# A change to a kernel

A Trainium2 kernel in raw Bass. Each change is traced through the code before it is run; then its result is given, and at the end why.

## The inputs

From the reference program:

~~~python
kernel_name = 'mk_conv_attn_hybrid_d2_conv_nhwc512_r4_5d5030'
~~~

The reference program's inputs, by name, type and shape:

~~~text
x: float32 [4, 16, 16, 128]
L0_conv_ln_g: float32 [128]
L0_conv_ln_b: float32 [128]
L0_conv_wq: float32 [128, 128]
L0_conv_bq: float32 [128]
L0_conv_wv: float32 [128, 128]
L0_conv_bv: float32 [128]
L0_conv_dw_w: float32 [128, 1, 7, 7]
L0_conv_dw_b: float32 [128]
L0_conv_pw_w: float32 [2, 128, 1, 1]
L0_conv_mq_w: float32 [128, 128]
L0_conv_mq_b: float32 [128]
L0_conv_mk_w: float32 [128, 128]
L0_conv_mk_b: float32 [128]
L0_conv_mv_w: float32 [128, 128]
L0_conv_mv_b: float32 [128]
L0_conv_mo_w: float32 [128, 128]
L0_conv_mo_b: float32 [128]
L0_conv_mlp_w: float32 [128, 128]
L0_conv_mlp_b: float32 [128]
L1_attn_w_qkv: float32 [384, 128]
L1_attn_w_proj: float32 [128, 128]
L1_attn_b_proj: float32 [128]
L1_ffn_Wq: float32 [512, 128]
L1_ffn_bq: float32 [512]
L1_ffn_ln_g: float32 [64]
L1_ffn_ln_b: float32 [64]
L1_ffn_keys0: float32 [64, 32]
L1_ffn_keys1: float32 [64, 32]
L1_ffn_expert_down: float32 [4096, 128]
L1_ffn_expert_up: float32 [4096, 128]
~~~

## The kernel

This version passes the check below. Parts that the changes do not touch are left out, as marked.

~~~python
from contextlib import ExitStack
import concourse.bass as bass
from concourse import mybir
ALU = mybir.AluOpType
ACT = mybir.ActivationFunctionType
X = mybir.AxisListType.X
F32 = mybir.dt.float32
F16 = mybir.dt.float16
BF16 = mybir.dt.bfloat16
U16 = mybir.dt.uint16
P = 128
B = 4
SIDE = 16
C = 128
NT = 2
N = NT * P
H = 8
DH = C // H
# ... lines 19 to 23 left out
TOP = 16
NK = 64
QD = 64
E = 128
# ... lines 28 to 31 left out
LO = 4
HI = E // LO
CONV_DVE = 4
FOLDED = 4
FILL = 2
# ... lines 37 to 53 stand in the diff
FRONT_JOBS = {
    "A1a": ["qimg", "qT"], "A1b": ["qhT"],
    "A2d": ["offs"],
    "A3a": ["WT"], "A3b": ["interp"], "A3c": ["vT"],
    "A4": ["kh", "vh"],
    "F5a": ["S0_0", "S0_1"], "F5c": ["P0_0", "P0_1"],
    "F6a": ["O0"], "F6b": ["aT"], "F6c": ["msa"],
    "F7a": ["zT"], "F7b": ["mlp"],
    "F8a": ["tT"], "F8b": ["k1", "q1"], "F8c": ["v1"],
# ... lines 63 to 65 left out
    "F10a": ["P1_0", "P1_1", "P1_2", "P1_3"], "F10b": ["P1_4", "P1_5", "P1_6", "P1_7"],
    "F11a": ["O1"], "F11t": ["OT"], "F11b": ["a1T"], "F11c": ["proj"],
    "F12": ["fT"],
}
EXPERT_JOBS = {
    "NS": ["keys"],
    "N0a": ["Q0"], "N0h": ["Q1"],
    "N0b": ["qsT0"], "N0c": ["S2_00", "S2_01"], "N0d": ["qsT1"], "N0e": ["S2_10", "S2_11"], "N0f": ["norm0"], "N0g": ["norm1"],
    "N3a": ["wT", "eT"], "N3h": ["wT1", "eT1"],
    "N4": ["I"],
    "N5a": ["G0"], "N5b": ["G1"],
    "N6a": ["Y"], "N6b": ["YT"],
}
ORDERS = {
    "tensor": """A1a.0 A1b.0 A2d.0 A3a.0 A3b.0 A3c.0 A4.0 F5a.0 A1a.1 A1b.1 F5c.0 F6a.0 W.0 NS.0 F6b.0 F6c.0 F7a.0 F7b.0
        F8a.0 W.1 W.2 F8b.0 F9b.0 F9a.0 A2d.1 F9c.0 A3a.1 A3b.1 A3c.1 A4.1 W.3 W.4 F9d.0 F8c.0 F10a.0 F10b.0
        F11a.0 W.5 F11t.0 F5a.1 F11b.0 F11c.0 A1a.2 F5c.1 F12.0 N0a.0 F6a.1 N0h.0 F6b.1 N0b.0 F6c.1 N0c.0 N0f.0
        N0d.0 F7a.1 F7b.1 N0e.0 F8a.1 F8b.1 N0g.0 F9b.1 F9a.1 A1b.2 F9c.1 A2d.2 F8c.1 A3a.2 F9d.1 A3b.2 A3c.2
        F10a.1 F10b.1 F11a.1 A4.2 W.6 W.7 F11t.1 F5a.2 F11b.1 F11c.1 N3a.0 N4.0 F5c.2 F12.1 N0a.1 N0h.1 W.8
        F6a.2 A1a.3 W.9 F6b.2 N0b.1 F6c.2 N0c.1 N0d.1 N0f.1 N5a.0 F7a.2 N0e.1 F7b.2 N5b.0 F8a.2 F8b.2 A2d.3
        F9b.2 F9a.2 F9c.2 N0g.1 F8c.2 N6a.0 A1b.3 F9d.2 A3a.3 F10a.2 A3b.3 F10b.2 A3c.3 F11a.2 N4.1 A4.3 F11t.2
        F5a.3 F11b.2 N6b.0 F11c.2 N3a.1 F5c.3 F12.2 N0a.2 N0h.2 F6a.3 F6b.3 N0b.2 F6c.3 N0c.2 N0f.2 N5a.1 N5b.1
        F7a.3 N0d.2 F7b.3 N0e.2 N0g.2 F8a.3 F8b.3 F9b.3 F9a.3 F9c.3 N6a.1 F9d.3 N4.2 F10a.3 F10b.3 F8c.3 F11a.3
        F11t.3 W.10 W.11 N6b.1 F11b.3 F11c.3 W.12 N3a.2 W.13 W.14 W.15 W.16 F12.3 N0a.3 N0h.3 N0b.3 N0c.3 N0f.3
        N0d.3 N0g.3 N0e.3 N5a.2 W.17 N5b.2 W.18 N4.3 N6a.2 N6b.2 N3a.3 N3h.3 N5a.3 N5b.3 N6a.3 N6b.3""".split(),
# ... lines 91 to 101 stand in the diff
        N2a.0 N0g.0 F8b.1 F9b.1 F9a.1 F9c.1 N2b.0 F9d.1 N2d.0 N2c.0 N2e.0 N2f.0 F11a.1 F5a.2 A0a.3 F11c.1 N3a.0
        N3b.0 N0a.1 F6a.2 N0h.1 N0b.1 N0d.1 F6c.2 N1_0.1 N1_1.1 N0f.1 N1_2.1 F7b.2 N2a.1 A2c.3 N5a.0 N2b.1 N5b.0
        F8b.2 F9b.2 F9a.2 F9c.2 N2c.1 N0g.1 F9d.2 N1_3.1 N2d.1 N2e.1 F11a.2 N2f.1 F5a.3 N6b.0 F11c.2 N3a.1 N0a.2
        N0h.2 A3a.1 F6a.3 N0b.2 N3b.1 A3a.2 N1_0.2 N0d.2 F6c.3 N0f.2 A3a.3 N1_1.2 N5a.1 N2a.2 N5b.1 F7b.3 N1_2.2
        F8b.3 N2b.2 N0g.2 F9b.3 F9a.3 F9c.3 N2c.2 F9d.3 N1_3.2 N2d.2 N2e.2 N2f.2 F11a.3 N6b.1 F11c.3 N3a.2 N0a.3
        N0h.3 N0b.3 N3b.2 N0d.3 N1_0.3 N1_1.3 N0f.3 N1_2.3 N1_3.3 N0g.3 N5a.2 N5b.2 N2a.3 N2d.3 N2b.3 N2c.3
        N6b.2 N2e.3 N2f.3 N3a.3 N3b.3 N3h.3 N3i.3 N5a.3 N5b.3 N6b.3""".split(),
    "gpsimd": """A2b.0 F8b.0 F8b.1 A3a.0 A0a.0 A0b.0 A2a.0 A4.0 A0a.1 A2b2.0 A2a2.0 A0b.1 NS.0 A2a.1 F8b.2 A2a2.1 F6c.0
        A2b.1 F8b.3 F7b.0 A2b2.1 A3a.1 A4.1 A0a.2 A0b.2 F11c.0 N0a.0 N0h.0 A2a.2 F6c.1 A2a2.2 A2b.2 A2b2.2 N0f.0
        F7b.1 N2a.0 N0g.0 A3a.2 N2d.0 N2c.0 A4.2 N2f.0 F11c.1 A0a.3 A0b.3 N0a.1 N0h.1 A2a.3 F6c.2 A2a2.3 A2b.3
        N0f.1 A2b2.3 F7b.2 N2a.1 A3a.3 N0g.1 N2d.1 A4.3 N2c.1 N2f.1 F11c.2 N0a.2 N0h.2 F6c.3 N0f.2 F7b.3 N2a.2
        N2c.2 N0g.2 N2d.2 N2f.2 F11c.3 N0a.3 N0h.3 N0f.3 N0g.3 N2a.3 N2d.3 N2c.3 N2f.3""".split(),
# ... lines 114 to 138 left out
VEC = {n: i for i, n in enumerate(["lng", "lnb", "bq", "bv", "dwb", "mqb", "mkb"])}
def offsets(parts):
    out, at = {}, 0
# ... lines 142 to 145 left out
def build(nc, x_in, wa_in, wb_in, ws_in, rows_in, out):
# ... lines 147 to 152 left out
    with ctx:
        def sb(name, shape, dt=F32):
            return ctx.enter_context(nc.sbuf_tensor(name, [P] + list(shape), dt))
        def sem(name):
            return ctx.enter_context(nc.semaphore(name))
# ... lines 158 to 164 left out
        def A(n):
            at, k = offA[n]
            return wa[:, at:at + k]
        def Bw(n):
            at, k = offB[n]
            return wb[:, at:at + k]
        def Sw(n):
            at, k = offS[n]
            return ws[:, at:at + k]
        def vec(n):
            at = offA["vecs"][0] + VEC[n]
# ... lines 176 to 226 left out
        selM = sb("selM", [NT * H])
        bias = sb("bias", [NT * H, 2, SEG])
        PT1 = sb("PT1", [H, 2, N])
        PT0 = sb("PT0", [4, N])
        t1 = sb("t1", [2, NT, C])
        fT = sb("fT", [2, N])
        onehot = sb("onehot", [HI * NCH * N], F16)
        OH = onehot[:, :].rearrange("p (n q v g) -> p n q v g", n=NCH * NT, q=4, v=HI)
        early = onehot[:, :].bitcast(F32)
        S = sb("S", [NT, 2 * H, NK])
        Sx = sb("Sx", [H, NK])
        queries = sb("queries", [NT, H * QD])
        sq = qn = queries
        sqT = queries[:, :, :].rearrange("p t (c n) -> p t c n", c=4)
        qsT = sb("qsT", [NT, 4, P])
        ssq = sb("ssq", [NT, 2, H])
        qrstd = sb("qrstd", [NT, H])
        nrm = sb("nrm", [NT * 2 * H])
        inv = sb("inv", [NT * 2 * H])
        vraw = sb("vraw", [NT * H, 2, TOP])
        v16 = sb("v16", [NT * H, 2, TOP])
# ... lines 248 to 259 stand in the diff
        we = weights[:, 0:2 * NT * H * CELLS].rearrange("p (a g c) -> p a g c", a=2, g=NT * H)
        R = weights[:, :].bitcast(F16).rearrange("p (s l n) -> p s l n", s=2, l=LO)
        masked = sb("masked", [2 * NT * H * CELLS])
# ... lines 263 to 269 stand in the diff
        YTs = W2[:, :, :].rearrange("p s n -> p (s n)")[:, 0:2 * N].bitcast(F32)
        outs = eT[:, 0, :].bitcast(F32).rearrange("p (t c) -> p t c", t=NT)
        kss = sb("kss", [3, 4])
        wmean = sb("wmean", [2, H])
        WqC = Bw("Wq")
        rpart = onehot[:, 0:NR].bitcast(BF16)
# ... lines 276 to 283 left out
        def row3(n):
            at, k = offR[n]
            return rows3[0:3, at:at + k]
# ... lines 287 to 316 left out
        qvar_ready = sem("qvar_ready")
        qrstd_ready = sem("qrstd_ready")
        sqT_ready = sem("sqT_ready")
        inv_ready = sem("inv_ready")
# ... lines 321 to 332 stand in the diff
        out_stored = sem("out_stored")
        dve_chain = sem("dve_chain")
        act_chain = sem("act_chain")
        pool_chain = sem("pool_chain")
        def full(eng, job, b):
            k, n = jobs[job, b]
            eng.wait_ge(bank_full[k], n)
            return psum[k]
        def freed(ins, job, b):
            ins.then_inc(bank_free[jobs[job, b][0]], 1)
        def read_out(eng, job, b):
            k, n = jobs[job, b]
            eng.wait_ge(bank_free[k], n)
        def chained(eng, semaphore):
            count = [0]
            def link(ins):
                count[0] += 1
                ins.then_inc(semaphore, 1)
                eng.wait_ge(semaphore, count[0])
# ... lines 352 to 361 left out
        def conv_rows(eng, first, last):
            dw = A("dw").rearrange("p (a b) -> p a b", a=KS)
            tv = taps[:, :, :].rearrange("p (a b) (y x) -> p y x a b", a=KS, y=G8)
            for ky in range(first, last):
                for kx in range(0, KS, 2):
                    n = min(2, KS - kx)
                    q = qpad[:, ky:ky + 15:2, kx:kx + 16].rearrange("p y (x r) -> p y x r", r=2)[:, :, :, 0:n]
                    ins = eng.tensor_tensor(tv[:, :, :, ky, kx:kx + n], q,
                                            dw[:, ky, kx:kx + n].unsqueeze(1).unsqueeze(1).broadcast_to(
                                                [P, G8, G8, n]), ALU.mult)
            return ins
        def sampling_weights(eng, unit, link, b):
            n = slice(0, NP_)
            read_out(eng, "offs", b)
            link(unit.tensor_tensor(crd[n, 0, :], tanh_[n, :], A("refs")[n, :], ALU.add))
            link(unit.tensor_scalar(crd[n, 1, :], crd[n, 0, :], 1.0, 4.0, ALU.add, ALU.mult))
            link(unit.tensor_scalar(crd[n, 2, :], crd[n, 1, :], 1.0, 0.5 * (SIDE - 1), ALU.add, ALU.mult))
            link(unit.tensor_tensor(hatw[n, 0, :, :], A("iota")[n, :].unsqueeze(1).broadcast_to([NP_, 2, SIDE]),
                                 crd[n, 2, :].unsqueeze(2).broadcast_to([NP_, 2, SIDE]), ALU.subtract))
            link(unit.tensor_scalar(hatw[n, 1, :, :], hatw[n, 0, :, :], 0.0, None, ALU.max))
            link(unit.tensor_scalar(hatw[n, 2, :, :], hatw[n, 0, :, :], 0.0, None, ALU.min))
            link(unit.tensor_tensor(hatw[n, 1, :, :], hatw[n, 2, :, :], hatw[n, 1, :, :], ALU.subtract))
            link(unit.tensor_scalar(hatw[n, 2, :, :], hatw[n, 1, :, :], 1.0, 0.0, ALU.add, ALU.max))
            unit.tensor_tensor(Wp[n, :, :], hatw[n, 2, 1, :].unsqueeze(2).broadcast_to([NP_, SIDE, SIDE]),
                            hatw[n, 2, 0, :].unsqueeze(1).broadcast_to([NP_, SIDE, SIDE]),
                            ALU.mult).then_inc(hatw_ready, 1)
        def first_halves(b):
            return list(range(NT)) if b < B - 1 else [0]
        def part(ap, halves):
            return ap if len(halves) == NT else ap.rearrange("p (c t n) -> p c t n", c=NCH, t=NT)[:, :, halves[0], :]
        def masks(unit, hi, halves):
            e = eT[0:KC, 2, :]
            if len(halves) == NT:
                return unit.tensor_scalar(OH[0:KC, :, :, hi, :], e.rearrange("p (n q g) -> p n q g", n=NCH * NT, q=4),
                                          float(LO * hi), None, ALU.is_equal)
            t = halves[0]
            return unit.tensor_scalar(OH[0:KC, t:NCH * NT:NT, :, hi, :],
                                      e.rearrange("p (n q g) -> p n q g", n=NCH * NT, q=4)[:, t:NCH * NT:NT],
                                      float(LO * hi), None, ALU.is_equal)
        block = ctx.enter_context(nc.Block())
        @block.sync
        def _(sp):
            sp.dma_start(x_sb[:, 0, :, :], x_in[0]).then_inc(x_loaded[0], 16)
            sp.dma_start(wa[:, :], wa_in).then_inc(wa_loaded, 16)
            sp.dma_start(bq_row[0:1, :], rows_in[0:1, 0:C]).then_inc(bq_loaded, 16)
# ... lines 407 to 416 left out
        def _(pe):
# ... lines 418 to 424 left out
            def bias_rows(o, n):
                mm(o[:, 0:N], ones3[0:3, :], row3(n).unsqueeze(1).broadcast_to([3, NT, C]), start=True, stop=False)
            def transposes(job, b, pairs):
                o = take(job, b)
                for at, src in pairs:
                    k, m = src.shape
                    last = nc.tensor.transpose(o[0:m, at:at + k], src, ident[0:k, 0:k])
                done(last, job, b)
            mm = nc.tensor.matmul
            def W(k):
                if k == 0:
                    pe.wait_ge(preset, 1)
                for _ in range(FILL):
                    mm(psum[7][:, :], ones3[:, :], ones3[:, :].unsqueeze(1).broadcast_to([P, 4, P]), start=True, stop=True)
# ... lines 439 to 453 left out
            def A1b(b):
# ... lines 455 to 461 left out
            def A3a(b):
# ... lines 463 to 465 left out
            def A3b(b):
# ... lines 467 to 471 left out
            def A3c(b):
# ... lines 473 to 478 left out
            def A4(b):
# ... lines 480 to 495 left out
            def F5c(b):
                banks = [take(f"P0_{j}", b) for j in range(2)]
                for t in range(NT):
                    read_out(pe, f"S0_{t}", b)
                    for hp in range(4):
                        at = (hp % 2) * N + t * P
# ... lines 502 to 504 left out
            def F6a(b):
# ... lines 506 to 509 left out
                for t in range(NT):
                    for hp in range(4):
                        at = (t * H + 2 * hp) * (DH + 1)
# ... lines 513 to 553 left out
            def F8c(b):
# ... lines 555 to 588 left out
            def F10a(b):
                read_out(pe, "bT", b)
                weights_of(b, 0)
            def F10b(b):
# ... lines 593 to 613 left out
            def F11t(b):
                read_out(pe, "O1", b)
                transposes("OT", b, [(t * N + j * P, OT[:, j, t * P:t * P + P]) for t in range(NT) for j in range(2)])
            def F11b(b):
# ... lines 618 to 627 left out
            def F12(b):
# ... lines 629 to 633 left out
            def query(b, t):
                o = take(f"Q{t}", b)
                mm(o[:, :], ones3[0:3, :], row3("fbq"), start=True, stop=False)
                if t == 0:
                    read_out(pe, "fT", b)
                done(mm(o[:, :], fT[:, b % 2, t * P:t * P + P], WqC[:, :], start=False, stop=True), f"Q{t}", b)
            def N0a(b):
# ... lines 641 to 644 left out
            def N0h(b):
# ... lines 646 to 649 left out
            def key_scores(b, t):
                read_out(pe, f"qsT{t}", b)
                for j in range(2):
                    o = take(f"S2_{t}{j}", b)
                    for i in range(2):
                        last = mm(o[:, i * 256:i * 256 + 256], qsT[:, t, 2 * j + i, :], KB[:, :],
                                  start=True, stop=True)
                    done(last, f"S2_{t}{j}", b)
            def N0b(b):
                query_transposes(b, 0)
            def N0c(b):
# ... lines 661 to 663 left out
            def N0d(b):
                query_transposes(b, 1)
            def N0e(b):
                key_scores(b, 1)
            def norms(b, t):
                pe.wait_ge(sqT_ready, NT * b + t + 1)
                o = take(f"norm{t}", b)
                for c in range(4):
                    last = mm(o[:, 4 * c:4 * c + 4], sqT[:, t, c, :], Bw("hm32"), start=True, stop=True)
                done(last, f"norm{t}", b)
            def N0f(b):
                norms(b, 0)
            def N0g(b):
# ... lines 677 to 683 stand in the diff
            def N3a(b):
                slot_transposes(b, first_halves(b), "T")
            def N3h(b):
                slot_transposes(b, [1], "T1")
            def N4(b):
                p = b % 2
                down = Bw("down").rearrange("p (l m) -> p l m", l=LO)
                fq = fT[:, p, :].rearrange("p (t q g) -> p q t g", t=NT, q=4)
                o = take("I", b)
                for q in range(4):
                    for lo in range(LO):
                        last = mm(o[HI * q:HI * q + HI, lo * 64:lo * 64 + 64], down[:, lo, :], fq[:, q],
                                  start=True, stop=True)
                done(last, "I", b)
            def N5a(b):
                pe.wait_ge(onehot_dve_ready, b + 1)
                scatter(b, 0)
            def N5b(b):
                if b == B - 1:
                    pe.wait_ge(onehot_dve_ready, b + 2)
                scatter(b, 1)
            def scatter(b, t):
                OHv = OH[0:KC, :, :, :, :].rearrange("p n q v g -> p n g (q v)")
                Rv = R[0:KC, :, :, :].rearrange("p s l (c t q g) -> p c t g s q l", c=NCH, t=NT, g=32)
                o = take(f"G{t}", b)
                for g in range(32):
                    for c in range(NCH):
                        for s in range(2):
                            last = mm(o[:, g * 16:g * 16 + 16], OHv[:, c * NT + t, g], Rv[:, c, t, g, s],
                                      start=(c == 0 and s == 0), stop=(c == NCH - 1 and s == 1))
                done(last, f"G{t}", b)
            def N6a(b):
                if b == 0:
                    pe.wait_ge(up_ready, 1)
                for t in range(NT):
                    read_out(pe, f"G{t}", b)
                o = take("Y", b)
                pv = prod[:, :, :, :].rearrange("p t g (q l) -> p l t q g", q=4)
                for lo in range(LO):
                    last = mm(o[:, 0:N], up[:, lo, :], pv[:, lo], start=(lo == 0), stop=(lo == LO - 1))
                done(last, "Y", b)
            def N6b(b):
                read_out(pe, "Y", b)
                transposes("YT", b, [(t * P, YTs[:, t * P:t * P + P]) for t in range(NT)])
            do = {"W": W, "A1a": A1a, "A1b": A1b, "A2d": A2d, "A3a": A3a, "A3b": A3b, "A3c": A3c, "A4": A4, "F5a": F5a,
                  "F5c": F5c, "F6a": F6a, "F6b": F6b, "F6c": F6c, "F7a": F7a, "F7b": F7b, "F8a":
                  F8a, "F8b": F8b, "F8c": F8c, "F9a": F9a, "F9b": F9b, "F9c": F9c, "F9d": F9d, "F10a": F10a,
                  "F10b": F10b, "F11a": F11a, "F11t": F11t, "F11b": F11b, "F11c": F11c, "F12": F12, "NS": NS,
                  "N0a": N0a, "N0h": N0h, "N0b": N0b, "N0c": N0c, "N0d": N0d, "N0e": N0e, "N0f": N0f, "N0g": N0g, "N3a": N3a, "N3h": N3h, "N4": N4, "N5a": N5a, "N5b": N5b, "N6a": N6a, "N6b": N6b}
# ... lines 733 to 736 left out
        def _(ac):
            fn = nc.scalar.activation
            link = chained(ac, act_chain)
            def normalized(k, src, b):
                ac.wait_ge(rstd_ready[k], b + 1)
                for t in range(NT):
                    last = fn(hat[:, k, t, :], src[:, t, :], ACT.Identity, scale=rstd[:, k, t:t + 1],
# ... lines 744 to 748 left out
            def A1a(b):
# ... lines 750 to 755 left out
                freed(fn(inner, o[:, 0:N].rearrange("p (a b) -> p a b", b=SIDE), ACT.Identity), "qimg", b)
                o = full(ac, "qT", b)
                freed(fn(qT[:, :].rearrange("p (c s) -> p s c", s=2),
                         o[:, 0:N].rearrange("p (s c) -> p s c", s=2), ACT.Identity, bias=vec("bq")), "qT", b)
            def A1b(b):
                o = full(ac, "qhT", b)
                freed(fn(qhT[:, b % 2, :], o[:, 0:N], ACT.Identity, bias=vec("mqb")), "qhT", b)
            def A2c(b):
                ac.wait_ge(conv_ready, b + 1)
                fn(osb[:, :], conv[:, :], ACT.Gelu, bias=vec("dwb")).then_inc(osb_ready, 1)
# ... lines 766 to 768 left out
            def A3a(b):
                o = full(ac, "WT", b)
                freed(fn(WTs[:, :, :], o[:, 0:NT * NP_].rearrange("p (s n) -> p s n", s=NT), ACT.Identity), "WT", b)
            def A3b(b):
                o = full(ac, "interp", b)
                freed(fn(ips[0:NP_, :], o[0:NP_, 0:C], ACT.Identity), "interp", b)
            def A3c(b):
# ... lines 776 to 778 left out
            def A4(b):
# ... lines 780 to 787 left out
            def F5b(b):
# ... lines 789 to 798 left out
            def F5c(b):
# ... lines 800 to 828 left out
            def F8c(b):
# ... lines 830 to 838 left out
            def F10a(b):
                weights_of(b, range(0, H // 2))
            def F10b(b):
# ... lines 842 to 847 left out
            def F11t(b):
                o = full(ac, "O1", b)
                freed(fn(OT[:, :, :], o[:, :].rearrange("p (j n) -> p j n", j=2), ACT.Identity), "O1", b)
            def F11b(b):
                o = full(ac, "a1T", b)
                freed(fn(attT[:, 1, :], o[:, 0:N], ACT.Identity), "a1T", b)
            def F12(b):
                normalized(3, t1[:, b % 2, :, :], b)
                stored(ac, b, 2)
                o = full(ac, "fT", b)
                freed(fn(fT[:, b % 2, :], o[:, 0:N], ACT.Identity), "fT", b)
            def squares(b, t):
# ... lines 860 to 862 left out
                fn(sq[:, t, :], o[:, :], ACT.Square).then_inc(sq_ready, 1)
            def N0a(b):
                squares(b, 0)
            def N0h(b):
                squares(b, 1)
            def gain_and_bias(b, t):
                o = full(ac, f"qsT{t}", b)
                freed(fn(qsT[:, t, :, :], o[:, :].rearrange("p (c n) -> p c n", c=4), ACT.Identity,
                         scale=Bw("fln")[:, 0:1], bias=Bw("fln")[:, 1:2]), f"qsT{t}", b)
                read_out(ac, f"qsT{t}", b)
                fn(sqT[:, t, :, :], qsT[:, t, :, :], ACT.Square).then_inc(sqT_ready, 1)
            def key_scores(b, t):
                if b >= 1:
                    ac.wait_ge(i16_ready, NT * (b - 1) + t + 1)
                for j in range(2):
                    o = full(ac, f"S2_{t}{j}", b)
                    freed(fn(S[:, t, 8 * j:8 * j + 8, :], o[:, :].rearrange("p (l e) -> p l e", e=NK),
                             ACT.Identity), f"S2_{t}{j}", b)
            def N0b(b):
                gain_and_bias(b, 0)
            def N0c(b):
                key_scores(b, 0)
            def N0d(b):
                gain_and_bias(b, 1)
            def N0e(b):
                key_scores(b, 1)
            def experts_and_exponentials(b, t):
# ... lines 890 to 903 stand in the diff
                o = full(ac, "e" + job, b)
                freed(fn(part(eT[0:KC, 0, :], halves), part(o[0:KC, :], halves), ACT.Copy), "e" + job, b)
            def N3a(b):
                if b >= 1:
# ... lines 908 to 911 left out
            def N3h(b):
                slot_copies(b, [1], "T1")
            def N4(b):
                if b >= 1:
                    read_out(ac, "G1", b - 1)
                o = full(ac, "I", b)
                for q in range(4):
                    r = slice(HI * q, HI * q + HI)
                    last = fn(act[r, :, :, q, :].rearrange("p t g l -> p (t g) l"),
                              o[r, 0:4 * 64].rearrange("p (l n) -> p n l", l=LO), ACT.Gelu)
                freed(last, "I", b)
            def N6a(b):
                o = full(ac, "Y", b)
                freed(fn(YTs[:, :], o[:, 0:N], ACT.Identity), "Y", b)
# ... lines 926 to 932 stand in the diff
                    do[s](b)
        @block.vector
        def _(dve):
            v = nc.vector
            link = chained(dve, dve_chain)
            def statistics(k, src):
                for t in range(NT):
                    last = v.bn_stats(stats[:, k, t, :], src[:, t, :])
# ... lines 941 to 944 left out
                v.tensor_scalar(negmean[:, k, :], mv[:, k, :, 0], -1.0, None, ALU.mult)
                v.tensor_scalar(veps[:, k, :], mv[:, k, :, 1], LN_EPS, None, ALU.add).then_inc(var_ready[k], 1)
# ... lines 947 to 950 left out
            def A2c(b):
# ... lines 952 to 957 left out
                v.tensor_reduce(conv[:, :], taps[:, 0:n, :].rearrange("p k n -> p n k"), X,
                                ALU.add).then_inc(conv_ready, 1)
            def A3a(b):
# ... lines 961 to 969 left out
            def normalize(job, k, b, step):
# ... lines 971 to 983 left out
            def F7b(b):
                read_out(dve, "mlp", b)
                v.tensor_tensor(t0[:, b % 2, :, :], gl[:, :, :], z[:, :, :], ALU.add).then_inc(t0_ready, 1)
                dve.wait_ge(t0_ready, b + 1)
                statistics(2, t0[:, b % 2, :, :])
            def F8b(b):
                read_out(dve, "k1", b)
                link(v.tensor_reduce(cent[:, :, :], kE[:, :, :].rearrange("p j (s n) -> p j s n", n=SEG), X, ALU.add))
                v.tensor_tensor(centBD[:, :, :].rearrange("p (j h) s -> p j h s", j=2),
                                cent[:, :, :].unsqueeze(2).broadcast_to([P, 2, 4, SEG]),
                                Bw("hm32").unsqueeze(1).unsqueeze(3).broadcast_to([P, 2, 4, SEG]),
                                ALU.mult).then_inc(centbd_ready, 1)
# ... lines 996 to 1012 left out
            def F9c(b):
# ... lines 1014 to 1018 left out
                v.tensor_tensor(bias[:, :, 1, :], pen[:, :, :],
                                selM[:, :].unsqueeze(2).broadcast_to([P, NT * H, SEG]),
                                ALU.subtract).then_inc(bias_ready, 1)
# ... lines 1022 to 1046 left out
            def NS(b):
# ... lines 1048 to 1055 left out
                v.tensor_tensor(kn[k, :].rearrange("p (a d) -> p a d", a=4),
                                keys[k, :].rearrange("p (a d) -> p a d", a=4),
                                kss[k, 2, :].unsqueeze(2).broadcast_to([NK, 4, 32]), ALU.mult).then_inc(kn_ready, 1)
# ... lines 1059 to 1076 left out
            def variances(b, t):
                dve.wait_ge(sq_ready, NT * b + t + 1)
                link(v.tensor_reduce(ssq[:, t, 0, :], sq[:, t, :].rearrange("p (h q) -> p h q", h=H), X, ALU.add))
                v.tensor_scalar(ssq[:, t, 1, :], ssq[:, t, 0, :], 1.0 / QD, LN_EPS, ALU.mult,
                                ALU.add).then_inc(qvar_ready, 1)
# ... lines 1082 to 1088 left out
            def N0a(b):
                variances(b, 0)
            def N0h(b):
                variances(b, 1)
            def N0b(b):
                normalized_queries(b, 0)
            def N0d(b):
# ... lines 1096 to 1116 left out
            def norms(b, t):
                n = slice(t * 2 * H, t * 2 * H + 2 * H)
# ... lines 1119 to 1132 left out
            def sums(b, t):
                n, h = slice(t * 2 * H, t * 2 * H + 2 * H), slice(t * H, t * H + H)
                dve.wait_ge(inv_ready, NT * b + t + 1)
                dve.wait_ge(i16_ready, NT * b + t + 1)
                v.tensor_tensor(v16[:, h, :, :].rearrange("p g a k -> p (g a) k"),
                                vraw[:, h, :, :].rearrange("p g a k -> p (g a) k"),
                                inv[:, n].unsqueeze(2).broadcast_to([P, 2 * H, TOP]),
                                ALU.mult).then_inc(v16_ready, 1)
                dve.wait_ge(v16_ready, NT * b + t + 1)
                for i0, r, c, at in CELL_BLOCKS:
# ... lines 1143 to 1149 stand in the diff
                link(last)
                for g in range(t * H, t * H + H):
                    last = v.match_replace(dst[:, g, :], c8[:, g, i, :], src[:, g, :], MARK)
                link(last)
            def chosen(b, t):
                h = slice(t * H, t * H + H)
                dve.wait_ge(we_ready, NT * b + t + 1)
                link(v.scalar_tensor_tensor(
                    wem[:, :, h, :].rearrange("p a g c -> p a (g c)"),
                    candm[:, h, :].rearrange("p g c -> p (g c)").unsqueeze(1).broadcast_to([P, 2, H * CELLS]), MARK,
                    we[:, :, h, :].rearrange("p a g c -> p a (g c)"), ALU.is_equal, ALU.mult))
                link(v.tensor_reduce(zs[:, 0, h], wem[:, 0, h, :], X, ALU.add))
                v.reciprocal(zs[:, 1, h], zs[:, 0, h]).then_inc(wem_ready, 1)
            def N2a(b):
                sums(b, 0)
                mark(b, 0, 0, cand, candx)
            def N2b(b):
                mark(b, 0, 1, candx, candm)
# ... lines 1168 to 1173 stand in the diff
                sums(b, 1)
                mark(b, 1, 0, cand, candx)
            def N2e(b):
                mark(b, 1, 1, candx, candm)
            def N2f(b):
                chosen(b, 1)
            def slot_rows(b, halves, job):
                n = b + halves[-1] if b == B - 1 else b
                read_out(dve, "e" + job, b)
                v.tensor_scalar(part(eT[0:KC, 1, :], halves), part(eT[0:KC, 0, :], halves), LO - 1, None, ALU.bitwise_and)
                v.tensor_scalar(part(eT[0:KC, 2, :], halves), part(eT[0:KC, 0, :], halves), E - LO, None,
# ... lines 1185 to 1187 left out
                freed(v.scalar_tensor_tensor(part(W2[0:KC, 1, :], halves), part(o[0:KC, :], halves), W_SCALE,
                                             part(W2[0:KC, 0, :], halves), ALU.mult, ALU.subtract), "w" + job, b)
                dve.wait_ge(eT_ready, n + 1)
                for lo in range(LO):
                    last = v.tensor_scalar(part(lom[0:KC, lo, :], halves), part(eT[0:KC, 1, :], halves), float(lo), None,
                                           ALU.is_equal)
                link(last)
                read_out(dve, "w" + job, b)
                for lo in range(LO):
                    if len(halves) == NT:
                        v.tensor_tensor(R[0:KC, :, lo, :], W2[0:KC, :, :],
                                        lom[0:KC, lo, :].unsqueeze(1).broadcast_to([KC, 2, NCH * N]), ALU.mult)
                    else:
                        for s in range(2):
                            v.tensor_tensor(part(R[0:KC, s, lo, :], halves), part(W2[0:KC, s, :], halves),
                                            part(lom[0:KC, lo, :], halves), ALU.mult)
            def N3a(b):
                if b >= 1:
                    full(dve, "G1", b - 1)
                slot_rows(b, first_halves(b), "T")
            def N3h(b):
                slot_rows(b, [1], "T1")
            def N3b(b):
                for hi in range(HI):
# ... lines 1212 to 1247 left out
        def _(pool):
            g_ = nc.gpsimd
# ... lines 1250 to 1261 left out
            g_.memset(vA[:, :, :, DH:DH + 1], 1.0).then_inc(preset, 1)
            pool.wait_ge(preset, 1)
            def inverse_root(k, b):
                pool.wait_ge(var_ready[k], b + 1)
                link(g_.tensor_tensor(rstd[:, k, :], veps[:, k, :], mhalf[:, 0:NT], ALU.pow))
                g_.tensor_tensor(shift[:, k, :], negmean[:, k, :], rstd[:, k, :], ALU.mult).then_inc(rstd_ready[k], 1)
# ... lines 1268 to 1270 left out
            def A0b(b):
# ... lines 1272 to 1276 left out
                g_.tensor_tensor(xln[:, :, :], xln[:, :, :],
                                 A("lnb").unsqueeze(1).broadcast_to([P, NT, C]), ALU.add).then_inc(xln_ready, 1)
            def A2a(b):
# ... lines 1280 to 1282 left out
                if b == 0:
                    conv_rows(g_, CONV_DVE, KS).then_inc(taps_pool_ready, 1)
# ... lines 1285 to 1302 left out
            def A3a(b):
                if b >= 1:
                    sampling_weights(pool, g_, link, b)
            def A4(b):
                read_out(pool, "kh", b)
                g_.tensor_tensor(kBD0[:, b % 2, :, :], khT[:, :].unsqueeze(1).broadcast_to([P, H, NP_]),
                                hm.unsqueeze(2).broadcast_to([P, H, NP_]), ALU.mult).then_inc(kbd0_ready, 1)
# ... lines 1310 to 1315 left out
            def NS(b):
                k = slice(0, NK)
                pool.wait_ge(kss_ready, 1)
                g_.tensor_tensor(kss[k, 2, :], kss[k, 1, :], mhalf[k, 0:4], ALU.pow).then_inc(kinv_ready, 1)
                pool.wait_ge(ws_loaded, 16)
                g_.tensor_copy(ident16[:, :], ident)
                g_.tensor_copy(Epat16[:, :], Sw("Epat"))
                g_.tensor_scalar(up[:, :, :].rearrange("p l c -> p (l c)"), Sw("upR"), 1.0 / W_SCALE, None,
                                 ALU.mult).then_inc(up_ready, 1)
            def query_roots(b, t):
                pool.wait_ge(qvar_ready, NT * b + t + 1)
                g_.tensor_tensor(qrstd[:, t, :], ssq[:, t, 1, :], mhalf[:, 0:H], ALU.pow).then_inc(qrstd_ready, 1)
            def N0a(b):
                query_roots(b, 0)
            def N0h(b):
                query_roots(b, 1)
            def inverse_norms(b, t):
                n = slice(t * 2 * H, t * 2 * H + 2 * H)
                read_out(pool, f"norm{t}", b)
                g_.tensor_tensor(inv[:, n], nrm[:, n], mhalf[:, 0:2 * H], ALU.pow).then_inc(inv_ready, 1)
            def N0f(b):
                inverse_norms(b, 0)
            def N0g(b):
# ... lines 1339 to 1368 stand in the diff
                if b >= 1:
                    full(pool, "G1", b - 1)
                    read_out(pool, "G1", b - 1)
                cells(b, 0)
            def N2c(b):
                if b >= 1:
                    read_out(pool, "eT", b - 1)
# ... lines 1376 to 1381 left out
            do = {"A0a": A0a, "A0b": A0b, "A2a": A2a, "A2a2": A2a2, "A2b": A2b, "A2b2": A2b2, "A3a": A3a, "A4": A4, "F6c": F6c, "F7b": F7b,
                  "F11c": F11c, "NS": NS, "N0a": N0a, "N0h": N0h, "N0f": N0f, "N0g": N0g, "N2a":
# ... lines 1384 to 1387 left out
def kernel(**inputs):
# ... lines 1389 to 1393 left out
    def bc(v, n=P):
        return np.broadcast_to(v.reshape(1, -1), (n, v.size))
# ... lines 1396 to 1443 left out
~~~

## The check

Each version is built for the chip and then run in the instruction-level simulator with its race detector on. The run must end, and the outputs must be finite and agree with the reference within bounds. A version can fail by a data race, a semaphore race, a deadlock, NaN or inf, wrong values, a read of memory that it has not written, or a refusal by the build. The simulator fills memory that was never written with NaN and refuses most reads of bytes that still belong to an earlier tile.

## Change 1, to the kernel above

~~~diff
--- before.py
+++ after.py
@@ -37,17 +37,8 @@
 W_SCALE = 2.0 ** 15
 CELL_BLOCKS = [(0, 1, 16, 0), (1, 1, 8, 16), (2, 2, 5, 24), (4, 4, 3, 34), (8, 8, 1, 46)]
 CELLS = 54
-SLOT_SUMS = [
-    (1, 1, 1, 53, -1, 8),
-    (9, 9, 1, 43, -3, 4),
-    (13, 13, 1, 29, -5, 2),
-    (15, 15, 1, 16, -5, 1),
-    (16, 18, 1, 44, -3, 4),
-    (20, 22, 1, 30, -5, 2),
-    (22, 27, 1, 36, -5, 2),
-]
-SLOT_COPIES = [(0, 0, 1, 1), (24, 17, 9, 2), (26, 32, 1, 1)]
-SLOTS = 27
+SLOT_SUMS = [(1, 8, 53, -1), (9, 4, 43, -3), (18, 4, 44, -3), (13, 2, 32, 4)]
+SLOTS = 32
 HC = 4
 KC = HC * SLOTS
 NCH = H // HC
@@ -91,11 +82,11 @@
     "scalar": """A0b.0 A1a.0 A2c.0 A2d.0 A1b.0 A3a.0 A3b.0 A3c.0 A4.0 A0b.1 F5b.0 A1a.1 A1b.1 F5c.0 F6b.0 F7a.0 F7b.0
         F8a.0 A2c.1 F8b.0 A2d.1 F9a.0 A3a.1 A3b.1 A3c.1 F8c.0 A4.1 F10a.0 F10b.0 A0b.2 F11t.0 F11b.0 F5b.1 F12.0
         F5c.1 N0a.0 N0h.0 F6b.1 N0b.0 N0c.0 A1a.2 F7a.1 N0d.0 F7b.1 N0e.0 F8a.1 F8b.1 N2p.0 A2c.2 F9a.1 A2d.2
-        A3a.2 F8c.1 A3b.2 A1b.2 N2q.0 A3c.2 F10a.1 F10b.1 F11t.1 A4.2 F11b.1 N3a.0 F5b.2 F12.1 F5c.2 N0a.1 N4.0
+        A3a.2 F8c.1 A3b.2 A1b.2 N2q.0 A3c.2 F10a.1 F10b.1 F11t.1 A4.2 F11b.1 N2r.0 N2s.0 N3a.0 F5b.2 F12.1 F5c.2 N0a.1 N4.0
         A0b.3 N0h.1 F6b.2 N0b.1 A1a.3 N0c.1 N0d.1 F7a.2 N0e.1 F7b.2 F8a.2 A2c.3 F8b.2 A2d.3 N2p.1 F9a.2 F8c.2
-        A3a.3 N6a.0 F10a.2 A3b.3 F10b.2 A1b.3 N2q.1 A3c.3 F11t.2 A4.3 F11b.2 F5b.3 N3a.1 F12.2 F5c.3 N0a.2 N0h.2
+        A3a.3 N6a.0 F10a.2 A3b.3 F10b.2 A1b.3 N2q.1 A3c.3 F11t.2 A4.3 F11b.2 F5b.3 N2r.1 N2s.1 N3a.1 F12.2 F5c.3 N0a.2 N0h.2
         F6b.3 N0b.2 N0c.2 N4.1 F7a.3 N0d.2 F7b.3 N0e.2 F8a.3 F8b.3 N2p.2 F9a.3 F10a.3 F10b.3 N6a.1 F8c.3 N2q.2
-        F11t.3 F11b.3 N3a.2 F12.3 N0a.3 N0h.3 N0b.3 N0c.3 N4.2 N0d.3 N0e.3 N6a.2 N2p.3 N2q.3 N3a.3 N3h.3 N4.3
+        F11t.3 F11b.3 N2r.2 N2s.2 N3a.2 F12.3 N0a.3 N0h.3 N0b.3 N0c.3 N4.2 N0d.3 N0e.3 N6a.2 N2p.3 N2q.3 N2r.3 N3a.3 N2s.3 N3h.3 N4.3
         N6a.3""".split(),
     "vector": """A0a.0 A2c.0 A3a.0 NB.0 A0a.1 F5a.0 NS.0 F6a.0 F6c.0 F7b.0 A2c.1 F8b.0 F9b.0 F9a.0 F9c.0 F9d.0 A0a.2
         F11a.0 F5a.1 F11c.0 N0a.0 F6a.1 N0b.0 N0h.0 F6c.1 N0d.0 N1_0.0 N1_1.0 N1_2.0 N0f.0 F7b.1 N1_3.0 A2c.2
@@ -248,12 +239,10 @@
         i16 = sb("i16", [NT * H, 2, TOP], U16)
         act = sb("act", [NT, 32, 4, LO])
         if_ = sb("if", [NT * H, 2, TOP])
-        ab = sb("ab", [NT * H, 2, TOP])
-        dv = ab
         cands = sb("cands", [2 * NT * H * CELLS])
         cand, candx = (cands[:, i * NT * H * CELLS:(i + 1) * NT * H * CELLS].rearrange(
             "p (g c) -> p g c", g=NT * H) for i in range(2))
-        candm = cand
+        candm = sb("candm", [NT * H, CELLS])
         lom = cands[:, 0:LO * NCH * N // 2].bitcast(F16).rearrange("p (l n) -> p l n", l=LO)
         c8 = sb("c8", [NT * H, 2, 8])
         weights = sb("weights", [LO * NCH * N])
@@ -263,7 +252,7 @@
         prod = masked[:, 0:NT * 32 * 4 * LO].rearrange("p (t g e) -> p t g e", t=NT, g=32)
         wem = masked[:, 0:2 * NT * H * CELLS].rearrange("p (a g c) -> p a g c", a=2, g=NT * H)
         zs = sb("zs", [2, NT * H])
-        slots = sb("slots", [2, NT * H, SLOTS])
+        es = sb("es", [NT * H, SLOTS])
         wn = sb("wn", [NT * H, SLOTS])
         W2 = sb("W2", [2, NCH * N], F16)
         eT = sb("eT", [3, NCH * N], U16)
@@ -321,12 +310,14 @@
         rows3_ready = sem("rows3_ready")
         v16_ready = sem("v16_ready")
         i16_ready = sem("i16_ready")
-        dv_ready = sem("dv_ready")
-        ab_ready = sem("ab_ready")
+        cand_ready = sem("cand_ready")
+        exp_ready = sem("exp_ready")
         if_ready = sem("if_ready")
         we_ready = sem("we_ready")
         wem_ready = sem("wem_ready")
+        merged_ready = sem("merged_ready")
         slots_ready = sem("slots_ready")
+        es_ready = sem("es_ready")
         eT_ready = sem("eT_ready")
         onehot_dve_ready = sem("onehot_dve_ready")
         out_ready = sem("out_ready")
@@ -677,7 +668,8 @@
                 norms(b, 1)
             def slot_transposes(b, halves, job):
                 pe.wait_ge(slots_ready, NT * b + halves[-1] + 1)
-                for kind, src in (("w", wn[:, :, :]), ("e", slots[:, 1, :, :])):
+                pe.wait_ge(es_ready, NT * b + halves[-1] + 1)
+                for kind, src in (("w", wn[:, :, :]), ("e", es[:, :, :])):
                     transposes(kind + job, b, [
                         ((c * NT + t) * P, src[:, t * H + c * HC:t * H + (c + 1) * HC, :].rearrange("p h s -> p (h s)"))
                         for c in range(NCH) for t in halves])
@@ -890,14 +882,24 @@
                 h = slice(t * H, t * H + H)
                 ac.wait_ge(i16_ready, NT * b + t + 1)
                 fn(if_[:, h, :, :], i16[:, h, :, :], ACT.Copy).then_inc(if_ready, 1)
-                ac.wait_ge(dv_ready, NT * b + t + 1)
-                fn(ab[:, h, :, :], dv[:, h, :, :], ACT.Exp).then_inc(ab_ready, 1)
+                ac.wait_ge(cand_ready, NT * b + t + 1)
+                fn(we[:, 0, h, :], cand[:, h, :], ACT.Exp).then_inc(exp_ready, 1)
             def N2p(b):
                 if b >= 1:
-                    read_out(ac, "G1", b - 1)
+                    full(ac, "G1", b - 1)
                 experts_and_exponentials(b, 0)
             def N2q(b):
                 experts_and_exponentials(b, 1)
+            def expert_slots(b, t):
+                h = slice(t * H, t * H + H)
+                if b >= 1:
+                    full(ac, "eT", b - 1)
+                ac.wait_ge(merged_ready, NT * b + t + 1)
+                fn(es[:, h, :], wem[:, 1, h, 0:SLOTS], ACT.Copy).then_inc(es_ready, 1)
+            def N2r(b):
+                expert_slots(b, 0)
+            def N2s(b):
+                expert_slots(b, 1)
             def slot_copies(b, halves, job):
                 o = full(ac, "w" + job, b)
                 link(fn(part(W2[0:KC, 0, :], halves), part(o[0:KC, :], halves), ACT.Identity, scale=W_SCALE))
@@ -926,7 +928,7 @@
             do = {"A0b": A0b, "A1a": A1a, "A1b": A1b, "A2c": A2c, "A2d": A2d, "A3a": A3a, "A3b": A3b, "A3c":
                   A3c, "A4": A4, "F5b": F5b, "F5c": F5c, "F6b": F6b, "F7a": F7a, "F7b": F7b, "F8a": F8a, "F8b":
                   F8b, "F8c": F8c, "F9a": F9a, "F10a": F10a, "F10b": F10b, "F11t": F11t, "F11b": F11b, "F12": F12, "N0a": N0a,
-                  "N0h": N0h, "N0b": N0b, "N0c": N0c, "N0d": N0d, "N0e": N0e, "N2p": N2p, "N2q": N2q, "N3a":
+                  "N0h": N0h, "N0b": N0b, "N0c": N0c, "N0d": N0d, "N0e": N0e, "N2p": N2p, "N2q": N2q, "N2r": N2r, "N2s": N2s, "N3a":
                   N3a, "N3h": N3h, "N4": N4, "N6a": N6a}
             for s, b in schedule("scalar"):
                 if s in do:
@@ -1143,7 +1145,8 @@
                     last = v.tensor_tensor(cand[:, h, at:at + r * c].rearrange("p g (r c) -> p g r c", r=r),
                                            v16[:, h, 0, i0:i0 + r].unsqueeze(3).broadcast_to([P, H, r, c]),
                                            v16[:, h, 1, 0:c].unsqueeze(2).broadcast_to([P, H, r, c]), ALU.add)
-                link(last)
+                last.then_inc(cand_ready, 1)
+                dve.wait_ge(cand_ready, NT * b + t + 1)
             def mark(b, t, i, src, dst):
                 for g in range(t * H, t * H + H):
                     last = v.max(c8[:, g, i, :], src[:, g, :])
@@ -1168,6 +1171,7 @@
             def N2c(b):
                 if b >= 1:
                     dve.wait_ge(slots_ready, NT * b)
+                    dve.wait_ge(es_ready, NT * b)
                     full(dve, "Y", b - 1)
                 chosen(b, 0)
             def N2d(b):
@@ -1339,30 +1343,23 @@
                 inverse_norms(b, 1)
             def cells(b, t):
                 h = slice(t * H, t * H + H)
-                pool.wait_ge(v16_ready, NT * b + t + 1)
-                vv = v16[:, h, :, :].rearrange("p g a k -> p (g a) k")
-                g_.tensor_tensor(dv[:, h, :, :].rearrange("p g a k -> p (g a) k"), vv,
-                                 vv[:, :, 0:1].broadcast_to([P, 2 * H, TOP]), ALU.subtract).then_inc(dv_ready, 1)
-                for s, (src, ready, op) in enumerate(((ab, ab_ready, ALU.mult), (if_, if_ready, ALU.add))):
-                    pool.wait_ge(ready, NT * b + t + 1)
-                    for i0, r, c, at in CELL_BLOCKS:
-                        last = g_.tensor_tensor(
-                            we[:, s, h, at:at + r * c].rearrange("p g (r c) -> p g r c", r=r),
-                            src[:, h, 0, i0:i0 + r].unsqueeze(3).broadcast_to([P, H, r, c]),
-                            src[:, h, 1, 0:c].unsqueeze(2).broadcast_to([P, H, r, c]), op)
+                pool.wait_ge(if_ready, NT * b + t + 1)
+                for i0, r, c, at in CELL_BLOCKS:
+                    last = g_.tensor_tensor(
+                        we[:, 1, h, at:at + r * c].rearrange("p g (r c) -> p g r c", r=r),
+                        if_[:, h, 0, i0:i0 + r].unsqueeze(3).broadcast_to([P, H, r, c]),
+                        if_[:, h, 1, 0:c].unsqueeze(2).broadcast_to([P, H, r, c]), ALU.add)
                 last.then_inc(we_ready, 1)
             def merge(b, t):
                 h = slice(t * H, t * H + H)
                 pool.wait_ge(wem_ready, NT * b + t + 1)
-                src, dst = wem[:, :, h, :], slots[:, :, h, :]
-                for at, c, step, n in SLOT_COPIES:
-                    g_.tensor_copy(dst[:, :, :, at:at + n], src[:, :, :, c:c + step * (n - 1) + 1:step])
-                for at, c, step, c2, step2, n in SLOT_SUMS:
-                    end = c2 + step2 * (n - 1) - 1
-                    last = g_.tensor_tensor(dst[:, :, :, at:at + n], src[:, :, :, c:c + n],
-                                            src[:, :, :, c2:end:step2], ALU.add)
-                link(last)
-                g_.tensor_tensor(wn[:, h, :], slots[:, 0, h, :],
+                for at, n, c, step in SLOT_SUMS:
+                    end = c + step * (n - 1) + (1 if step > 0 else -1)
+                    last = g_.tensor_tensor(wem[:, :, h, at:at + n], wem[:, :, h, at:at + n],
+                                            wem[:, :, h, c:end:step], ALU.add)
+                last.then_inc(merged_ready, 1)
+                pool.wait_ge(merged_ready, NT * b + t + 1)
+                g_.tensor_tensor(wn[:, h, :], wem[:, 0, h, 0:SLOTS],
                                  zs[:, 1, h].unsqueeze(2).broadcast_to([P, H, SLOTS]), ALU.mult)\
                     .then_inc(slots_ready, 1)
             def N2a(b):
~~~

### Trace

**Step 1. The diff, hunk by hunk.**
- Constants: `SLOT_SUMS` becomes four in-place sums, `SLOT_COPIES` goes, `SLOTS` goes 27 to 32, `KC = 4 * SLOTS` goes 108 to 128.
- Scalar order: N2r.b and N2s.b are added.
- Buffers: `ab` and `dv` go; `candm` gets its own memory; `slots` becomes `es` [16, 32].
- Semaphores: `dv_ready` and `ab_ready` go; `cand_ready`, `exp_ready`, `merged_ready` and `es_ready` come.
- Tensor: `slot_transposes` also waits on `es_ready` and reads `es`.
- Scalar: Exp reads `cand` and writes `we[:, 0]`; `full` replaces `read_out` in N2p; `expert_slots` copies `wem[:, 1, h, 0:32]` to `es`.
- Scalar `do`: two names are added.
- Vector `sums`: `link(last)` becomes an increment of and a wait on `cand_ready`.
- Vector N2c: adds a wait on `es_ready`.
- Pool: `cells` builds only `we[:, 1]`; `merge` sums inside `wem` and writes `wn`.

**Step 2. Does the slot merge keep every selectable cell?** Cells 0..15 are row 0, 16..23 row 1, 24..28 row 2, 29..33 row 3, 34..45 rows 4 to 7 with three columns each, and 46..53 column 0 of rows 8 to 15.
- (1, 8, 53, -1): end = 53 - 7 - 1 = 45, so cells 1..8 take 53..46. For the first pair, (0,1) and (15,0) together need 17 chosen cells, above 16. For the last, (0,8) and (8,0) also need 17.
- (9, 4, 43, -3): end = 33, so 9..12 take 43, 40, 37, 34. (0,9) with (7,0) needs 17.
- (18, 4, 44, -3): end = 34, so 18..21 take 44, 41, 38, 35. (1,2) with (7,1) needs 18.
- (13, 2, 32, 4): end = 32 + 4 + 1 = 37, so 13 and 14 take 32 and 36. (3,3) alone needs 16 and excludes (0,13); (4,2) needs 15 and excludes (0,14).

Cells 33, 39, 42 and 45 need 20, 18, 21 and 24 chosen cells, so they cannot be selected apart from ties. The mapping is sound. All second sources are at 32 or above and all destinations below 32, so the four sums do not depend on each other.

**Step 3. Shapes.** KC = 128 fits the partitions; a transpose source is 4 * 32 = 128 columns. `es` and `wn` are [16, 32], and the rearrangement gives 128. On space, `candm` (864 floats) replaces `slots` (864), `es` (512) replaces `ab` (512), and `wn` grows by 80 floats, 320 bytes. The total cannot be formed from the printed lines, and the growth is small.

**Step 4. Exp without the subtracted maximum.** Softmax is invariant under the shift, and `chosen` still divides by the sum through `zs`. The inputs are normalised query and key scores by the printed `inv` and `kn` lines. Overflow does not look likely, though the exact scale is in lines left out. `wn` stays near or below 1, so 2^15 times it fits fp16.

**Step 5. Who orders `cand` for the Scalar read?** `sums` does `last.then_inc(cand_ready, 1)`, and Scalar does `ac.wait_ge(cand_ready, NT * b + t + 1)`. The five block writes are on Vector in order, and the last one increments. Counts for b=0 are 1 and 2; for b=3 they are 7 and 8. Vector runs N2a.b before N2d.b, so t order holds. The marks write `candx` and then the new `candm`, so they no longer overwrite `cand` under Exp. `lom` overlays `cands` floats 0..1023 and is written in N3a, after `eT` arrives. That needs `es_ready`, which comes behind Exp on the Scalar queue, and the Trainium skill describes that queue as strict FIFO. For b=3, N3a.3 needs `es_ready` 7 from N2r.3, which stands after N2q.3. The write after read closes there.

**Step 6. Who orders the write of `we[:, 0]` before its read?** Writer: `fn(we[:, 0, h, :], cand[:, h, :], ACT.Exp).then_inc(exp_ready, 1)`. Reader: `chosen` on Vector, with `we[:, :, h, :]` as second tensor, so both planes. Its only entry wait is `dve.wait_ge(we_ready, NT * b + t + 1)`.

In the old code `we_ready` covered both planes, because Pool wrote both. Now Pool writes plane 1 alone, after `pool.wait_ge(if_ready, ...)`. Scalar increments `if_ready` on the Copy before Exp, so `we_ready` says nothing about Exp. No hunk adds a wait on `exp_ready`. The name is new, so no unchanged left-out line can hold one, and `chosen` is printed whole and untouched.

**Step 7. Could another wait carry the order by accident?** Take b=0, t=1. Vector runs N2d.0, N2c.0, N2e.0, N2f.0.
- N2d.0: `sums` raises `cand_ready` to 2, then marks.
- N2c.0: `chosen(0, 0)` waits `we_ready` 1; the b >= 1 waits are skipped.
- N2e.0: marks only, with Vector's own chain.
- N2f.0: `chosen(0, 1)` waits `we_ready` 2.

Exp for t=1 cannot start before `cand_ready` is 2, which happens inside N2d.0. From there to N2f.0 Vector meets only `dve_chain`, its own `cand_ready` and Pool's `we_ready`. Pool's second `cells` needs `if_ready` 2, given before that Exp. The left-out Pool lines cannot name `exp_ready`. For them to cover Exp they would have to wait on something Scalar finishes after N2q.0. Pool's `cells` in N2d.0, which raises the `we_ready` that Vector awaits, shows no such source, and `merge` in N2c.0 waits on Vector's `wem_ready`.

The read in N2f.0 is therefore unordered against the Exp write of `we[:, 0, 8:16, :]`. It recurs for b=2 and b=3. For b=3 Vector's N2a.3, N2d.3, N2b.3, N2c.3 run together, so t=0 is open too.

**Step 8. Remaining places.**
- N2p's `full(ac, "G1", b - 1)` protects the `R` bytes that alias `we`: the scatter matmuls must be finished. That closes.
- `es` is rewritten after `full(ac, "eT", b - 1)`, once the earlier transposes are done. That closes.
- `wem` plane 1 is read by Scalar after `merged_ready`. Vector's next write through `wem` waits on `es_ready` NT * b, all earlier copies. That closes.
- Pool's `wn` write reads `wem` after waiting on `merged_ready`, which its last sum raises. Each core reads its own partitions.
- Deadlock: N2r.0 waits for Pool's merge. Pool's A4.2 before N2f.0 needs Scalar's A4.2, which stands earlier than N2r.0. N3a.3 before N2s.3 needs only `es_ready` 7. No cycle shows.

**Step 9. Weighing.** The merge, the aliasing and the new queue entries hold. The one fault is `exp_ready`, incremented and never awaited, while Vector reads the bytes it should guard. The long marks may let Exp finish first in time and keep values right, but the detector looks for order. The forecast is a data race on `we[:, 0]` between Scalar's Exp and Vector's `scalar_tensor_tensor`.

Verdict before the run: it fails with a data race (chance of passing: 4 in 100).

### Result

The version failed with a data race.

~~~text
RaceCondition: Single-core race (core 0)
READ(weights) without proper synchronization with prior op WRITE(weights) which is Activation instruction #122, but this READ is only synchronized with Activation instructions through #121.
Prior Instruction I-2548 : ACT Activation wait:S[cand_ready]>=2 out=[dt.float32@weights_set+432:[[2048, 128], [1, 432]]] in=[dt.float32@cands_set+432:[[1728, 128], [1, 432]], 0, 1, 0] func=ActivationFunctionType.Exp  update:S[exp_ready]++1
Current Instruction I-3583 : DVE TensorScalarPtr wait:S[we_ready]>=2 out=[dt.float32@masked_set+432:[[1728, 128], [864, 2], [1, 432]]] in=[dt.float32@candm_set+432:[[864, 128], [0, 2], [1, 432]], -300000000000000000000000000000000000000, dt.float32@weights_set+432:[[2048, 128], [864, 2], [1, 432]]] op0=AluOpType.is_equal reverse0=False op1=AluOpType.mult reverse1=False apply_transpose=False is_tensor_scalar_addr=False is_scalar_tensor_tensor=True is_tensor_tensor_scan=False negate_second_output=False  update:S[dve_chain]++1
~~~

## Trying a fix

Steps 6 and 7 found this fault. The prior WRITE(weights) is Activation instruction #122, the Exp at offset 432 that increments `exp_ready`; the DVE read waits only for `we_ready` at 2, and is covered through #121. A wait on `exp_ready` in `chosen` serves both halves in every batch.

~~~diff
--- before.py
+++ after.py
@@ -1158,4 +1158,5 @@
                 h = slice(t * H, t * H + H)
                 dve.wait_ge(we_ready, NT * b + t + 1)
+                dve.wait_ge(exp_ready, NT * b + t + 1)
                 link(v.scalar_tensor_tensor(
                     wem[:, :, h, :].rearrange("p a g c -> p a (g c)"),
~~~

Scalar raises `exp_ready` once per half, in the order N2p.b, N2q.b, so the awaited count names exactly the Exp that writes this half. Each Exp needs only `cand_ready` from N2a.b or N2d.b, which Vector runs before the matching `chosen`, so no cycle shows. No memory is added. What remains is a second fault hidden behind the race, in left-out host code for 32 slots or in the scale of the unshifted exponentials; that looks less likely. Chance of passing: 87 in 100.

The patched version passed the check.

The passing run confirms that this order was missing and shows no second fault in the check; the patched version was not run on a chip. The patch cures the fault with one wait and keeps the rest of the change. It gives up only the unsafe overlap of `chosen` with its Exp. "Each Exp needs only `cand_ready`" is false: for b >= 1, N2p.b first runs `full(ac, "G1", b - 1)`, and the Copy ahead waits for `i16_ready`.

## Why change 1 failed

A reader of bytes from two producers must be ordered after both, here by its own waits or through a chain of other waits. In the kernel before the change Pool wrote both planes of `we`, so `we_ready` covered them.

The rule comes from the code and the message, and the Trainium skill's overview agrees: engines run in parallel and only semaphores order them. A chip is exposed too, since a late Exp would leave stale or half-written weights. The Vector marks in between may hide it in time; not run.

The trace in hindsight. Steps 6 and 7 decided it, and for the pair in the message they hold.

Step 8 is false where it says that N3a.3 "needs only `es_ready` 7". `slot_transposes` also waits for `slots_ready` at 2 * 3 + 0 + 1 = 7, which Pool's merge in N2c.3 gives; the order still has no printed cycle.

Recounted and holding: the merge pairs of step 2, the 1024 floats of `lom`, and the 80 added floats of `wn`.

Step 4 rests partly on left-out scaling. The patched version keeps the unshifted Exp, the in-place merge and the new queue entries, and its outputs agree within the bounds. That run covers them together on the check's inputs; none was tested alone. The t=0 case at b=3 in step 7 was not shown as a separate race; the patch's wait covers it too.

To carry over. When one engine's share of a buffer moves to another engine, check that every reader of the moved share is ordered after its new producer, directly or through other waits. A new semaphore that is incremented and never awaited orders nothing, so look for what else orders the bytes it was meant to guard.
